# A change to a kernel

A Trainium2 kernel in raw Bass. Each change is traced through the code before it is run; then its result is given, and at the end why.

## The inputs

From the reference program:

~~~python
kernel_name = 'mk_conv_preact_d2_conv_nhwc128_db3f7d'
~~~

The reference program's inputs, by name, type and shape:

~~~text
x: float32 [64, 56, 56, 128]
L0_conv_qkv_w: float32 [128, 384]
L0_conv_qkv_b: float32 [384]
L0_conv_proj_w: float32 [128, 128]
L0_conv_proj_b: float32 [128]
L1_conv_qkv_w: float32 [128, 384]
L1_conv_qkv_b: float32 [384]
L1_conv_proj_w: float32 [128, 128]
L1_conv_proj_b: float32 [128]
L1_conv_bias_table: float32 [169, 4]
~~~

## The kernel

This version passes the check below. Parts that the changes do not touch are left out, as marked.

~~~python
from contextlib import ExitStack
import concourse.bass as bass
from concourse import mybir
F32 = mybir.dt.float32
ACT = mybir.ActivationFunctionType
ALU = mybir.AluOpType
AX = mybir.AxisListType
IMAGES, SIDE, CH = 64, 56, 128
WS, SHIFT, HEADS, GROUPS = 7, 3, 4, 32
HD = CH // HEADS
N = WS * WS
WPAD = 64
WINS = SIDE // WS
PAIRS = WINS // 2
STRIPS = SIDE // WS
TOK = WINS * N
PITCH = SIDE + SHIFT
ROWS_STRIP = WS * PITCH
IMG = PITCH * PITCH
RING = 3
TOTAL = IMAGES * STRIPS
LAG = 2 * STRIPS
LEAD = 2 * STRIPS
JT = 4
PT = TOK // JT
VW = HD + 1
GN_EPS = 1e-5
TABLE_SIDE = 2 * WS - 1
SCALE = {"A": float(CH) ** -0.5, "B": float(HD) ** -0.5}
STEPS = 2 * TOTAL
ALONE = LAG
HP_ORDER = (1, 0)
SCHEDULE = [(-2, 2, False), (2, ALONE - 2, True), (ALONE - 2, ALONE + 4, False),
# ... lines 34 to 40 left out
        self.n, self.stream, self.strip = n, stream, strip
        self.parity = parity
        self.part = part
# ... lines 44 to 58 left out
def walk(eng, body):
    for lo, hi, looped in SCHEDULE:
        if looped:
            with eng.Fori(0, (hi - lo) // 2) as it:
                for u in (lo, lo + 1):
                    body(*[later(step_at(u + k), it) for k in (-2, -1, 0, 1, 2)])
        else:
            for u in range(lo, hi):
                body(*[step_at(u + k) for k in (-2, -1, 0, 1, 2)])
def at_least(eng, sem, value):
    if not isinstance(value, int) or value > 0:
        eng.wait_ge(sem, value)
def when(eng, value, wanted, body):
    if isinstance(value, int):
        if value == wanted:
            body()
    else:
        with eng.If(value == wanted):
            body()
def ring_at(eng, strip):
    r = strip % (RING * STRIPS)
    gap = IMG - STRIPS * ROWS_STRIP
    if isinstance(strip, int):
        return r * ROWS_STRIP + (r // STRIPS) * gap
    r = eng.snap(r)
    return eng.snap(r * ROWS_STRIP + (r >> 3) * gap).with_bounds(min_val=0, max_val=RING * IMG - gap - ROWS_STRIP)
def rows(ring, off, col, width=SIDE, n=WS):
    v = ring[:, bass.ds(off + col, (n - 1) * PITCH + width)]
    return bass.AP(v.tensor, v.offset, [v.ap[0], [PITCH, n], [1, width]])
X_MEAN, X_VAR = 0, 1
X1_CHAN, X1_MEAN, X1_VAR = 0, 3, 5
def at_time(eng, step, phase, body):
    if step is None or not step.leads:
        return
    if isinstance(step.g, int):
        if STRIPS <= step.g < TOTAL + STRIPS:
            when(eng, step.g % STRIPS, phase, body)
    elif step.part == 1:
        when(eng, step.g & (STRIPS - 1), phase, body)
    else:
        when(eng, step.g, phase + (STRIPS if step.part == 0 else TOTAL), body)
def window_attention_layers(nc, x, qkv_w, qkv_b, proj_w, proj_b, bias_rev, mask, ident_in, group_in, out):
    with ExitStack() as ctx:
        ctx.enter_context(nc.allow_non_contiguous_dma("small loads of biases and the relative bias table"))
        def sb(name, shape):
            return ctx.enter_context(nc.sbuf_tensor(name, shape, F32))
        def sem(name):
            return ctx.enter_context(nc.semaphore(name))
        score_banks = ctx.enter_context(nc.psum_tensor("score_banks", [128, HEADS, 512], F32))
        q_bank, k_bank = [ctx.enter_context(nc.psum_tensor(f"{b}_bank", [128, 512], F32)) for b in ("q", "k")]
        o_banks = ctx.enter_context(nc.psum_tensor("o_banks", [128, 2, 512], F32))
        y_bank = k_bank
        v_bank, ot_bank = o_banks[:, 0, :], o_banks[:, 1, :]
        o_groups = o_banks[:, :, 0:HEADS * 2 * VW].rearrange("p b (g v) -> p b g v", v=VW)
        swap_bank = score_banks[:, 2, :]
        stat_col = swap_bank[:, 508:509]
        ident = sb("ident", [128, 128])
        group_avg = sb("group_avg", [128, 128])
        w_qkv = {s: sb(f"w_qkv_{s}", [CH, 3 * CH]) for s in "AB"}
        w_proj = {s: sb(f"w_proj_{s}", [CH, CH]) for s in "AB"}
        b_qkv = {s: sb(f"b_qkv_{s}", [CH, 3]) for s in "AB"}
        b_proj = {s: sb(f"b_proj_{s}", [CH, 1]) for s in "AB"}
        b_q_scaled = {s: sb(f"b_q_scaled_{s}", [CH, 1]) for s in "AB"}
        mask_tab = sb("mask_tab", [128, 2 * PAIRS * N])
        bias_tab = sb("bias_tab", [128, HEADS * N])
        minus_half = sb("minus_half", [128, 1])
        eps = sb("eps", [128, 1])
        idle_dve = sb("idle_dve", [128, 1])
        zero = sb("zero", [128, 1])
        xr = sb("xr", [128, RING * IMG])
        x1r = sb("x1r", [128, RING * IMG])
# ... lines 130 to 134 left out
        logits = sb("logits", [128, HEADS, PAIRS, N])
        neg_max = sb("neg_max", [128, HEADS, PAIRS])
# ... lines 137 to 144 left out
        bn = {s: sb(f"bn_{s}", [128, STRIPS * 6]) for s in "AB"}
        chan = {s: sb(f"chan_{s}", [128, 2]) for s in "AB"}
        gmean = {s: sb(f"gmean_{s}", [128, 1]) for s in "AB"}
        dev = {s: sb(f"dev_{s}", [128, 1]) for s in "AB"}
        dev2 = {s: sb(f"dev2_{s}", [128, 1]) for s in "AB"}
        spread = {s: sb(f"spread_{s}", [128, 1]) for s in "AB"}
        gvar = {s: sb(f"gvar_{s}", [128, 1]) for s in "AB"}
        grstd = {s: sb(f"grstd_{s}", [128, 1]) for s in "AB"}
        cur_mean = {s: sb(f"cur_mean_{s}", [128, 1]) for s in "AB"}
        cur_rstd = {s: sb(f"cur_rstd_{s}", [128, 1]) for s in "AB"}
# ... lines 155 to 159 left out
        x_swapped = sem("x_swapped")
# ... lines 161 to 167 left out
        scores_done = sem("scores_done")
        biased = sem("biased")
        max_done = sem("max_done")
        shifted = sem("shifted")
        exp_done = sem("exp_done")
# ... lines 173 to 178 left out
        x1_written = sem("x1_written")
        y_swapped, y_staged, y_stored = sem("y_swapped"), sem("y_staged"), sem("y_stored")
        bn_done = {s: sem(f"bn_done_{s}") for s in "AB"}
        chan_done = {s: sem(f"chan_done_{s}") for s in "AB"}
        gmean_mm = {s: sem(f"gmean_mm_{s}") for s in "AB"}
        gmean_out = {s: sem(f"gmean_out_{s}") for s in "AB"}
        spread_out = {s: sem(f"spread_out_{s}") for s in "AB"}
        gvar_mm = {s: sem(f"gvar_mm_{s}") for s in "AB"}
        gvar_out = {s: sem(f"gvar_out_{s}") for s in "AB"}
        pool_step = sem("pool_step")
        stats_cur = {s: sem(f"stats_cur_{s}") for s in "AB"}
        def stat_matmul(pe, s, image):
            at_least(pe, chan_done[s], image + 1)
            nc.tensor.matmul(stat_col, group_avg[:, :], chan[s][:, 0:1], start=True, stop=True)\
                .then_inc(gmean_mm[s], 1)
        def spread_matmul(pe, s, image):
            at_least(pe, spread_out[s], image + 1)
            nc.tensor.matmul(stat_col, group_avg[:, :], spread[s][:, :], start=True, stop=True)\
                .then_inc(gvar_mm[s], 1)
        def mean_copy(act, s, image):
            at_least(act, gmean_mm[s], image + 1)
            nc.scalar.copy(gmean[s][:, :], stat_col).then_inc(gmean_out[s], 1)
        def var_copy(act, s, image):
            at_least(act, gvar_mm[s], image + 1)
            nc.scalar.activation(gvar[s][:, :], stat_col, ACT.Identity, bias=eps[:, :]).then_inc(gvar_out[s], 1)
        def image_before(t):
            return (t >> 3) - 1
        def v_half(step, a):
            src = o_banks[a * WPAD:(a + 1) * WPAD, 0, :].rearrange("p (g h d) -> p g h d", g=4, h=HEADS)
            dst = v_bd[step.parity][a * WPAD:(a + 1) * WPAD].rearrange("p b w h a v -> p (b w) h a v")
            return dst[:, :, :, a, 0:HD], src
        def slot_of(c, parity=0):
            return c % 2 if isinstance(c, int) else parity
        block = ctx.enter_context(nc.Block())
        @block.sync
        def _(sp):
            def chunk(images, k):
                at = k * (TOK * CH)
                return bass.AP(images.tensor, at if isinstance(k, int) else sp.snap(at),
                               [[JT * CH, PT], [1, JT * CH]])
            def load(c, k, slot, swapped):
                src = chunk(x, k)
                if not isinstance(swapped, int):
                    swapped = sp.snap(swapped)
                at_least(sp, x_swapped, swapped)
                sp.dma_start(x_in[slot][:, :], src).then_inc(x_loaded[slot], 16)
            for slot in range(2):
                load(slot, slot, slot, 0)
            sp.dma_start(ident[:, :], ident_in).then_inc(consts_in, 16)
            sp.dma_start(group_avg[:, :], group_in).then_inc(consts_in, 16)
            for s in "AB":
                sp.dma_start(w_qkv[s][:, :], qkv_w[s]).then_inc(consts_in, 16)
                sp.dma_start(w_proj[s][:, :], proj_w[s]).then_inc(consts_in, 16)
                sp.dma_start(b_qkv[s][:, :], qkv_b[s].rearrange("(t p) -> p t", p=CH)).then_inc(consts_in, 16)
                sp.dma_start(b_proj[s][:, :], proj_b[s].rearrange("(p o) -> p o", o=1)).then_inc(consts_in, 16)
            sp.dma_start(mask_tab[:, :], mask).then_inc(consts_in, 16)
            def relative_bias(q):
                first = (WS - 1 - q // WS) * TABLE_SIDE + WS - 1 - q % WS
                src = bass.AP(bias_rev.tensor, bias_rev.offset + first,
                              [[TABLE_SIDE ** 2, 1], [TABLE_SIDE ** 2, HEADS], [TABLE_SIDE, WS], [1, WS]])
                dst = bias_tab[q:q + 1, :].rearrange("p (h a b) -> p h a b", h=HEADS, a=WS)
                sp.dma_start(dst, src).then_inc(bias_in, 16)
            for c in range(2, LEAD + 1):
                load(c, c, c % 2, c - 1)
                if c == 2:
                    sp.wait_ge(buffers_set, 1)
                for q in range((c - 2) * 4, min((c - 1) * 4, N)):
                    relative_bias(q)
            sp.wait_ge(bias_in, N * 16)
            sp.dma_start(bias_tab[WPAD:WPAD + N, :], bias_tab[0:N, :]).then_inc(bias_in, 16)
            def step(before, prev, cur, nxt, after):
                if cur is not None and cur.stream == "A":
                    c = cur.strip + LEAD + 1
                    if isinstance(c, int):
                        if c < TOTAL + LEAD:
                            paired = c < LAG + LEAD
                            load(c, c % TOTAL, c % 2 if paired else 0, c - 1 if paired else c)
                    elif cur.part == 0:
                        load(c, c, 1 - cur.parity, c - 1)
                    else:
                        load(c, c % TOTAL, 0, c)
                if before is not None and before.stream == "B":
                    m = before.strip
                    at_least(sp, y_staged, m + 1)
                    sp.dma_start(chunk(out, m), out_st[:, :]).then_inc(y_stored, 16)
            walk(sp, step)
            sp.wait_ge(y_stored, TOTAL * 16)
        @block.gpsimd
        def _(pool):
            nc.gpsimd.memset(zero[:, :], 0.0)
            nc.gpsimd.memset(minus_half[:, :], -0.5).then_inc(pool_step, 1)
            pool.wait_ge(pool_step, 1)
            def pad_image(ring, img, done, to_low):
                off = img % RING * IMG
                own = SHIFT if to_low else 0
                for r0, c0, n, width, dr, dc in ((own, 0, SIDE, SHIFT, 0, 1), (0, own, SHIFT, SIDE, 1, 0),
                                                 (0, 0, SHIFT, SHIFT, 1, 1)):
                    first = rows(ring, off + r0 * PITCH, c0, width, n)
                    second = rows(ring, off + (r0 + dr * SIDE) * PITCH, c0 + dc * SIDE, width, n)
                    dst, src = (first, second) if to_low else (second, first)
                    nc.gpsimd.tensor_copy(dst, src).then_inc(done, 1)
            def finish_stats(s, img, before):
                pool.wait_ge(gmean_out[s], img + 1)
                nc.gpsimd.tensor_tensor(dev[s][:, :], chan[s][:, 0:1], gmean[s][:, :], ALU.subtract)\
                    .then_inc(pool_step, 1)
                pool.wait_ge(pool_step, before + 1)
                nc.gpsimd.tensor_tensor(dev2[s][:, :], dev[s][:, :], dev[s][:, :], ALU.mult)\
                    .then_inc(pool_step, 1)
                pool.wait_ge(pool_step, before + 2)
                nc.gpsimd.tensor_tensor(spread[s][:, :], dev2[s][:, :], chan[s][:, 1:2], ALU.add)\
                    .then_inc(spread_out[s], 1)
                pool.wait_ge(gvar_out[s], img + 1)
                nc.gpsimd.tensor_tensor(grstd[s][:, :], gvar[s][:, :], minus_half[:, :], ALU.pow)\
                    .then_inc(pool_step, 1)
                pool.wait_ge(pool_step, before + 3)
            def publish(s, normed):
                for to, of in ((cur_mean[s], gmean[s]), (cur_rstd[s], grstd[s])):
                    at_least(pool, norm_done, normed)
                    nc.gpsimd.tensor_tensor(to[:, :], of[:, :], zero[:, :], ALU.add).then_inc(stats_cur[s], 1)
            pool.wait_ge(x_stored, STRIPS)
            pad_image(xr, 0, x_padded, False)
            finish_stats("A", 0, 1)
            publish("A", 0)
            pool.wait_ge(x_stored, 2 * STRIPS)
            pad_image(xr, 1, x_padded, False)
            def image(i, before, a_normed, b_normed):
                finish_stats("A", i + 1, before)
                if b_normed is not None:
                    pool.wait_ge(x1_written, i * STRIPS)
                    pad_image(x1r, i - 1, x1_padded, True)
                    finish_stats("B", i - 1, before + 3)
                publish("A", a_normed)
                if b_normed is not None:
                    publish("B", b_normed)
                pool.wait_ge(x_stored, (i + 3) * STRIPS)
                pad_image(xr, i + 2, x_padded, False)
            image(0, 4, STRIPS, None)
            image(1, 7, 2 * STRIPS, 0)
            with pool.Fori(2, IMAGES) as i:
                image(i, i * 6 + 1, i * 16 - 1, i * 16)
            pool.wait_ge(x1_written, TOTAL)
            pad_image(x1r, IMAGES - 1, x1_padded, True)
            finish_stats("B", IMAGES - 1, IMAGES * 6 + 1)
            publish("B", STEPS - STRIPS)
        @block.scalar
        def _(act):
            act.wait_ge(consts_in, 16 * 11)
            act.wait_ge(buffers_set, 2)
            act.wait_ge(banks_set, 1)
            def store_chunk(c, with_stats, step=None):
                def after_swap(copy, s, image):
                    at_least(act, x_swapped, c + 1)
                    copy(act, s, image)
                if step is not None:
                    at_time(act, step, X1_MEAN, lambda: after_swap(mean_copy, "B", image_before(step.g)))
                    at_time(act, step, X1_VAR, lambda: after_swap(var_copy, "B", image_before(step.g)))
                if with_stats:
                    when(act, c & 7, X_MEAN, lambda: after_swap(mean_copy, "A", image_before(c)))
                    when(act, c & 7, X_VAR, lambda: after_swap(var_copy, "A", image_before(c)))
                dst = rows(xr, ring_at(act, c), 0)
                dst = bass.AP(dst.tensor, dst.offset, [dst.ap[0], [PITCH, WS], [JT, SIDE // JT], [1, JT]])
                src = swap_bank[:, 0:TOK].rearrange("p (j r q) -> p r q j", j=JT, r=WS)
                at_least(act, x_swapped, c + 1)
                nc.scalar.copy(dst, src).then_inc(x_stored, 1)
            def exponentials(st, k):
                at_least(act, shifted, st.n * 2 + k + 1)
                heads = slice(2 * HP_ORDER[k], 2 * HP_ORDER[k] + 2)
                nc.scalar.activation(
                    probs[:, heads].rearrange("p h j k -> p (h j) k")[:, :, 0:N],
                    logits[:, heads].rearrange("p h j k -> p (h j) k"), ACT.Exp).then_inc(exp_done, 1)
            with act.Fori(0, STRIPS) as c:
                store_chunk(c, False)
            with act.Fori(STRIPS, LEAD) as c:
                store_chunk(c, True)
            def step(before, prev, cur, nxt, after):
                if nxt is not None:
                    s = nxt.stream
                    at_least(act, q_done, nxt.n + 1)
                    nc.scalar.activation(q_t[:, :], q_bank[:, 0:TOK], ACT.Identity,
                                         bias=b_q_scaled[s][:, :], scale=SCALE[s]).then_inc(q_copied, 1)
                    at_least(act, k_done, nxt.n + 1)
                    nc.scalar.activation(k_t[:, :], k_bank[:, 0:TOK], ACT.Identity,
                                         bias=b_qkv[s][:, 1:2]).then_inc(k_copied, 1)
                if cur is not None:
                    exponentials(cur, 1)
                if cur is not None and cur.stream == "A":
                    store_chunk(cur.strip + LEAD, True, cur)
                else:
                    at_time(act, cur, X1_MEAN, lambda: mean_copy(act, "B", image_before(cur.g)))
                    at_time(act, cur, X1_VAR, lambda: var_copy(act, "B", image_before(cur.g)))
                if before is not None and before.stream == "B":
                    m = before.strip
                    at_least(act, y_stored, m * 16)
                    at_least(act, y_swapped, m + 1)
                    nc.scalar.copy(out_st[:, :], score_banks[0:PT, 2, :]).then_inc(y_staged, 1)
                if nxt is not None:
                    at_least(act, v_done, nxt.n + 1)
                    nc.scalar.copy(*v_half(nxt, 0)).then_inc(v_copied0, 1)
                if prev is not None:
                    at_least(act, ot_done, prev.n + 1)
                    src = ot_bank.rearrange("p (w q) -> p w q", q=WPAD)[:, :, 0:N]\
                        .rearrange("p w (i j) -> p w i j", j=WS)
                    dst = o_t[:, :].rearrange("p (i w j) -> p w i j", w=WINS, j=WS)
                    nc.scalar.activation(dst, src, ACT.Identity, bias=b_qkv[prev.stream][:, 2:3])\
                        .then_inc(ot_copied, 1)
                if cur is not None:
                    for k, hp in enumerate(HP_ORDER):
                        at_least(act, pt_done, cur.n * 2 + k + 1)
                        src = score_banks[:, hp, :].rearrange("p (b q) -> p b q", q=WPAD)[:, :, 0:N]
                        dst = probs_t[:, hp].rearrange("p a b w q -> p (a b w) q")
                        nc.scalar.copy(dst, src).then_inc(pt_copied, 1)
                if nxt is not None:
                    exponentials(nxt, 0)
            walk(act, step)
        @block.vector
        def _(dve):
# ... lines 395 to 405 left out
            nc.vector.tensor_scalar(b_q_scaled["A"][:, :], b_qkv["A"][:, 0:1], SCALE["A"], None, ALU.mult)
            nc.vector.tensor_scalar(b_q_scaled["B"][:, :], b_qkv["B"][:, 0:1], SCALE["B"], None, ALU.mult)\
# ... lines 408 to 411 left out
            def chunk_stats(c):
                at_least(dve, x_stored, c + 1)
                nc.vector.bn_stats(bn["A"][:, bass.ds((c & 7) * 6, 6)], rows(xr, ring_at(dve, c), 0))\
                    .then_inc(bn_done["A"], 1)
            def channel_stats(s, count):
                at_least(dve, bn_done[s], count)
                nc.vector.memset(idle_dve[:, :], 0.0)
                nc.vector.bn_aggr(chan[s][:, :], bn[s][:, :]).then_inc(chan_done[s], 1)
            for first in (0, STRIPS):
                with dve.Fori(first, first + STRIPS) as c:
                    chunk_stats(c)
                if first == 0:
                    channel_stats("A", STRIPS)
            dve.wait_ge(stats_cur["A"], 2)
            channel_stats("A", 2 * STRIPS)
            def normalise(st):
                s, strip = st.stream, st.strip
                at_least(dve, v_done, st.n - 1)
                img = strip >> 3
                at_least(dve, stats_cur[s], img * 2 + 2)
                at_least(dve, x_padded if s == "A" else x1_padded, img * 3 + 3)
                off = ring_at(dve, strip)
                start = SHIFT * PITCH + SHIFT if s == "A" else 0
                v = rows(xr if s == "A" else x1r, off + start, 0)
                src = bass.AP(v.tensor, v.offset, [v.ap[0], [WS, WINS], [PITCH, WS], [1, WS]])
                dst = xn[st.parity][:, :].rearrange("p (w q) -> p w q", q=WPAD)[:, :, 0:N]\
                    .rearrange("p w (i j) -> p w i j", j=WS)
                nc.vector.tensor_scalar(dst, src, cur_mean[s][:, :], cur_rstd[s][:, :],
                                        ALU.subtract, ALU.mult).then_inc(norm_done, 1)
            def of_heads(hp):
                return slice(2 * hp, 2 * hp + 2)
            def in_bank(hp):
                return score_banks[:, of_heads(hp), 0:PAIRS * N]
            def add_table(st, k):
                hp = HP_ORDER[k]
                n = st.n * 2 + k + 1
                if st.stream == "A":
                    def mask_last():
                        table = mask_tab[:, PAIRS * N:2 * PAIRS * N]
                        table = bass.AP(table.tensor, table.offset, [table.ap[0], [0, 2], [1, PAIRS * N]])
                        at_least(dve, scores_done, n)
                        nc.vector.tensor_tensor(in_bank(hp), in_bank(hp), table, ALU.add).then_inc(biased, 1)
                    def mask_usual():
                        half, cols = slice(WPAD, WPAD + N), slice((PAIRS - 1) * N, PAIRS * N)
                        table = mask_tab[half, cols]
                        table = bass.AP(table.tensor, table.offset, [table.ap[0], [0, 2], [1, N]])
                        bank = score_banks[half, of_heads(hp), cols]
                        at_least(dve, scores_done, n)
                        nc.vector.tensor_tensor(bank, bank, table, ALU.add).then_inc(biased, 1)
                    last = (st.strip & 7) + 1 >> 3
                    when(dve, last, 1, mask_last)
                    when(dve, last, 0, mask_usual)
                else:
                    if k == 0:
                        at_least(dve, bias_in, (N + 1) * 16)
                    table = bias_tab[:, 2 * hp * N:(2 * hp + 2) * N]
                    table = bass.AP(table.tensor, table.offset, [table.ap[0], [N, 2], [0, PAIRS], [1, N]])
                    at_least(dve, scores_done, n)
                    nc.vector.tensor_tensor(logits[:, of_heads(hp)],
                                            in_bank(hp).rearrange("p h (j k) -> p h j k", k=N), table, ALU.add)\
                        .then_inc(biased, 1)
            def scores_of(st, k):
                hp = HP_ORDER[k]
                if st.stream == "A":
                    return in_bank(hp).rearrange("p h (j k) -> p h j k", k=N)
                return logits[:, of_heads(hp)]
            def row_max(st, k):
                n = st.n * 2 + k + 1
                at_least(dve, biased, n)
                nc.vector.tensor_reduce(neg_max[:, of_heads(HP_ORDER[k])], scores_of(st, k), AX.X, ALU.max,
                                        negate=True).then_inc(max_done, 1)
            def subtract_max(st, k):
                n = st.n * 2 + k + 1
                at_least(dve, max_done, n)
                top = neg_max[:, of_heads(HP_ORDER[k])]
                top = bass.AP(top.tensor, top.offset, [top.ap[0], [PAIRS, 2], [1, PAIRS], [0, N]])
                nc.vector.tensor_tensor(logits[:, of_heads(HP_ORDER[k])], scores_of(st, k), top, ALU.add)\
                    .then_inc(shifted, 1)
            def add_residual(st):
                s = st.stream
                off = ring_at(dve, st.strip)
                at_least(dve, y_done, st.n + 1)
                y = y_bank[:, 0:TOK].rearrange("p (i c) -> p i c", i=WS)
                if s == "A":
                    place = off + SHIFT * PITCH
                    nc.vector.scalar_tensor_tensor(
                        rows(x1r, place, SHIFT), y, b_proj[s][:, :], rows(xr, place, SHIFT),
                        ALU.add, ALU.add).then_inc(y_taken, 1)
                else:
                    nc.vector.scalar_tensor_tensor(
                        y_t[:, :].rearrange("p (i c) -> p i c", i=WS), y, b_proj[s][:, :],
                        rows(x1r, off, 0), ALU.add, ALU.add).then_inc(y_taken, 1)
# ... lines 504 to 511 left out
            def scale_outputs(st):
                at_least(dve, sums_safe, st.n + 1)
                nc.vector.reciprocal(inv_sums[:, :, :], sums[:, :, :]).then_inc(sums_inverted, 1)
                at_least(dve, sums_inverted, st.n + 1)
                inv = inv_sums[:, :, :]
                inv = bass.AP(inv.tensor, inv.offset, [inv.ap[0], [2 * HEADS, 2], [1, 2 * HEADS], [0, HD]])
                nc.vector.tensor_tensor(
                    o_sb[:, :, :].rearrange("p (b a) (h d) -> p b (a h) d", b=2, h=HEADS),
                    o_groups[:, :, :, 0:HD], inv, ALU.mult).then_inc(o_scaled, 1)
            def step(before, prev, cur, nxt, after):
                if nxt is not None:
                    at_least(dve, v_done, nxt.n + 1)
                    nc.vector.tensor_copy(*v_half(nxt, 1)).then_inc(v_copied1, 1)
                chunk = cur.strip + LEAD if cur is not None and cur.stream == "A" else None
                if nxt is not None:
                    add_table(nxt, 0)
                if after is not None:
                    normalise(after)
                if nxt is not None:
                    row_max(nxt, 0)
                if chunk is not None:
                    chunk_stats(chunk)
                if nxt is not None:
                    subtract_max(nxt, 0)
                if chunk is not None:
                    when(dve, chunk & 7, STRIPS - 1, lambda: channel_stats("A", chunk + 1))
                if prev is not None:
                    add_residual(prev)
                if cur is not None:
                    clamp_sums(cur)
                if prev is not None and prev.stream == "A":
                    x1_stats(prev)
                if cur is not None:
                    scale_outputs(cur)
                if nxt is not None:
                    add_table(nxt, 1)
                at_time(dve, cur, X1_CHAN, lambda: channel_stats_x1(cur))
                if nxt is not None:
                    row_max(nxt, 1)
                    subtract_max(nxt, 1)
            def channel_stats_x1(cur):
                at_least(dve, x1_written, (cur.g >> 3) * STRIPS)
                nc.vector.memset(idle_dve[:, :], 0.0)
                nc.vector.bn_aggr(chan["B"][:, :], bn["B"][:, :]).then_inc(chan_done["B"], 1)
            walk(dve, step)
        @block.tensor
        def _(pe):
            pe.wait_ge(consts_in, 16 * 11)
            pe.wait_ge(banks_set, 1)
            pe.wait_ge(buffers_set, 2)
            def swap_chunk(c, slot, loaded, with_stats):
                if with_stats:
                    when(pe, c & 7, X_MEAN, lambda: stat_matmul(pe, "A", image_before(c)))
                    when(pe, c & 7, X_VAR, lambda: spread_matmul(pe, "A", image_before(c)))
                at_least(pe, x_loaded[slot], loaded)
                for j in range(JT):
                    last = nc.tensor.transpose(swap_bank[:, j * PT:(j + 1) * PT],
                                               x_in[slot][:, j * CH:(j + 1) * CH], ident[0:PT, 0:PT])
                last.then_inc(x_swapped, 1)
            def first_chunks(half_c):
                for slot in range(2):
                    c = half_c * 2 + slot
                    at_least(pe, x_stored, c)
                    swap_chunk(c, slot, half_c * 16 + 16, not isinstance(c, int))
            first_chunks(0)
            with pe.Fori(1, LEAD // 2) as half_c:
                first_chunks(half_c)
            pe.wait_ge(x_stored, LEAD)
            def scores(hp):
                for win in range(WINS):
                    j, half = place(win)
                    for h in (2 * hp, 2 * hp + 1):
                        last = nc.tensor.matmul(
                            score_banks[half * WPAD:half * WPAD + N, h, j * N:(j + 1) * N],
                            q_t[h * HD:(h + 1) * HD, win * N:(win + 1) * N],
                            k_t[h * HD:(h + 1) * HD, win * N:(win + 1) * N], start=True, stop=True)
                last.then_inc(scores_done, 1)
            def step(before, prev, cur, nxt, after):
                if nxt is not None:
                    w, tokens = w_qkv[nxt.stream], xn[nxt.parity]
                    moving = tokens[:, :].rearrange("p (w q) -> p w q", q=WPAD)[:, :, 0:N]
                    at_least(pe, norm_done, nxt.n + 1)
                    at_least(pe, q_copied, nxt.n)
                    nc.tensor.matmul(q_bank[:, 0:TOK], w[:, 0:CH], moving, start=True, stop=True)\
                        .then_inc(q_done, 1)
                    at_least(pe, y_taken, nxt.n - 2)
                    nc.tensor.matmul(k_bank[:, 0:TOK], w[:, CH:2 * CH], moving, start=True, stop=True)\
                        .then_inc(k_done, 1)
                if cur is not None:
                    image = image_before(cur.g)
                    at_least(pe, shifted, cur.n * 2 + 1)
                    def mean_b():
                        stat_matmul(pe, "B", image)
                        if cur.stream == "B":
                            at_least(pe, gmean_out["B"], image + 1)
                    def var_b():
                        spread_matmul(pe, "B", image)
                        if cur.stream == "B":
                            at_least(pe, gvar_out["B"], image + 1)
                    at_time(pe, cur, X1_MEAN, mean_b)
                    at_time(pe, cur, X1_VAR, var_b)
                if cur is not None and cur.stream == "A":
                    c = cur.strip + LEAD
                    if cur.part == 0:
                        slot = cur.parity
                        loaded = ((c >> 1) + 1) * 16
                    else:
                        slot = 0
                        loaded = (c - (LAG + LEAD) // 2 + 1) * 16
                    swap_chunk(c, slot, loaded, True)
                if before is not None and before.stream == "B":
                    at_least(pe, y_taken, before.n + 1)
                    for j in range(JT):
# ... lines 625 to 662 left out
                    if before is not None and before.stream == "B":
                        at_least(pe, y_staged, before.strip + 1)
                    scores(HP_ORDER[0])
                if prev is not None:
                    at_least(pe, ot_copied, prev.n + 1)
                    nc.tensor.matmul(y_bank[:, 0:TOK], w_proj[prev.stream][:, :], o_t[:, :],
                                     start=True, stop=True).then_inc(y_done, 1)
# ... lines 670 to 687 left out
def kernel(x, L0_conv_qkv_w, L0_conv_qkv_b, L0_conv_proj_w, L0_conv_proj_b,
# ... lines 689 to 698 left out
    for last in range(2):
# ... lines 700 to 714 left out
    d = {k: nc.dram_tensor(f"in_{k}", v.shape, mybir.dt.from_np(v.dtype), kind="ExternalInput").ap()
         for k, v in feeds.items()}
    out = nc.dram_tensor("out", feeds["x"].shape, F32, kind="ExternalOutput").ap()
# ... lines 718 to 724 left out
~~~

## The check

Each version is built for the chip and then run in the instruction-level simulator with its race detector on. The run must end, and the outputs must be finite and agree with the reference within bounds. A version can fail by a data race, a semaphore race, a deadlock, NaN or inf, wrong values, a read of memory that it has not written, or a refusal by the build. The simulator fills memory that was never written with NaN and refuses most reads of bytes that still belong to an earlier tile.

## Change 1, to the kernel above

~~~diff
--- before.py
+++ after.py
@@ -85,18 +85,33 @@
 def rows(ring, off, col, width=SIDE, n=WS):
     v = ring[:, bass.ds(off + col, (n - 1) * PITCH + width)]
     return bass.AP(v.tensor, v.offset, [v.ap[0], [PITCH, n], [1, width]])
-X_MEAN, X_VAR = 0, 1
-X1_CHAN, X1_MEAN, X1_VAR = 0, 3, 5
-def at_time(eng, step, phase, body):
+CHAN, MEAN, VAR = 0, 1, 5
+def at_phase(eng, step, phases, body, first_x=0, order="AB"):
     if step is None or not step.leads:
         return
-    if isinstance(step.g, int):
-        if STRIPS <= step.g < TOTAL + STRIPS:
-            when(eng, step.g % STRIPS, phase, body)
+    g = step.g
+    x_image, x1_image = (g >> 3) + 1, (g >> 3) - 1
+    def both(phase):
+        for s in order:
+            body(phase, s, x_image if s == "A" else x1_image)
+    if isinstance(g, int):
+        if g % STRIPS in phases:
+            for s in order:
+                if s == "A" and first_x <= g < TOTAL:
+                    body(g % STRIPS, "A", x_image)
+                if s == "B" and STRIPS <= g < TOTAL + STRIPS:
+                    body(g % STRIPS, "B", x1_image)
+    elif step.part == 1 and len(phases) == 1:
+        when(eng, g & (STRIPS - 1), phases[0], lambda: both(phases[0]))
     elif step.part == 1:
-        when(eng, step.g & (STRIPS - 1), phase, body)
+        when(eng, g & 3, MEAN & 3, lambda: [when(eng, g & (STRIPS - 1), p, lambda: both(p)) for p in phases])
     else:
-        when(eng, step.g, phase + (STRIPS if step.part == 0 else TOTAL), body)
+        for p in phases:
+            if step.part == 0:
+                when(eng, g, p, lambda: body(p, "A", x_image))
+                when(eng, g, p + STRIPS, lambda: both(p))
+            else:
+                when(eng, g, p + TOTAL, lambda: body(p, "B", x1_image))
 def window_attention_layers(nc, x, qkv_w, qkv_b, proj_w, proj_b, bias_rev, mask, ident_in, group_in, out):
     with ExitStack() as ctx:
         ctx.enter_context(nc.allow_non_contiguous_dma("small loads of biases and the relative bias table"))
@@ -111,7 +126,7 @@
         v_bank, ot_bank = o_banks[:, 0, :], o_banks[:, 1, :]
         o_groups = o_banks[:, :, 0:HEADS * 2 * VW].rearrange("p b (g v) -> p b g v", v=VW)
         swap_bank = score_banks[:, 2, :]
-        stat_col = swap_bank[:, 508:509]
+        stat_col = {"A": q_bank[:, 508:509], "B": q_bank[:, 509:510]}
         ident = sb("ident", [128, 128])
         group_avg = sb("group_avg", [128, 128])
         w_qkv = {s: sb(f"w_qkv_{s}", [CH, 3 * CH]) for s in "AB"}
@@ -123,7 +138,8 @@
         bias_tab = sb("bias_tab", [128, HEADS * N])
         minus_half = sb("minus_half", [128, 1])
         eps = sb("eps", [128, 1])
-        idle_dve = sb("idle_dve", [128, 1])
+        idle_dve = {s: sb(f"idle_dve_{s}", [128, 1]) for s in "AB"}
+        idle_after = {s: sb(f"idle_after_{s}", [128, 1]) for s in "AB"}
         zero = sb("zero", [128, 1])
         xr = sb("xr", [128, RING * IMG])
         x1r = sb("x1r", [128, RING * IMG])
@@ -189,20 +205,22 @@
         stats_cur = {s: sem(f"stats_cur_{s}") for s in "AB"}
         def stat_matmul(pe, s, image):
             at_least(pe, chan_done[s], image + 1)
-            nc.tensor.matmul(stat_col, group_avg[:, :], chan[s][:, 0:1], start=True, stop=True)\
+            nc.tensor.matmul(stat_col[s], group_avg[:, :], chan[s][:, 0:1], start=True, stop=True)\
                 .then_inc(gmean_mm[s], 1)
         def spread_matmul(pe, s, image):
             at_least(pe, spread_out[s], image + 1)
-            nc.tensor.matmul(stat_col, group_avg[:, :], spread[s][:, :], start=True, stop=True)\
+            nc.tensor.matmul(stat_col[s], group_avg[:, :], spread[s][:, :], start=True, stop=True)\
                 .then_inc(gvar_mm[s], 1)
         def mean_copy(act, s, image):
             at_least(act, gmean_mm[s], image + 1)
-            nc.scalar.copy(gmean[s][:, :], stat_col).then_inc(gmean_out[s], 1)
+            nc.scalar.copy(gmean[s][:, :], stat_col[s]).then_inc(gmean_out[s], 1)
         def var_copy(act, s, image):
             at_least(act, gvar_mm[s], image + 1)
-            nc.scalar.activation(gvar[s][:, :], stat_col, ACT.Identity, bias=eps[:, :]).then_inc(gvar_out[s], 1)
-        def image_before(t):
-            return (t >> 3) - 1
+            nc.scalar.activation(gvar[s][:, :], stat_col[s], ACT.Identity, bias=eps[:, :]).then_inc(gvar_out[s], 1)
+        def stat_copy(act):
+            return lambda phase, s, image: (mean_copy if phase == MEAN else var_copy)(act, s, image)
+        def stat_product(pe):
+            return lambda phase, s, image: (stat_matmul if phase == MEAN else spread_matmul)(pe, s, image)
         def v_half(step, a):
             src = o_banks[a * WPAD:(a + 1) * WPAD, 0, :].rearrange("p (g h d) -> p g h d", g=4, h=HEADS)
             dst = v_bd[step.parity][a * WPAD:(a + 1) * WPAD].rearrange("p b w h a v -> p (b w) h a v")
@@ -277,7 +295,7 @@
                     second = rows(ring, off + (r0 + dr * SIDE) * PITCH, c0 + dc * SIDE, width, n)
                     dst, src = (first, second) if to_low else (second, first)
                     nc.gpsimd.tensor_copy(dst, src).then_inc(done, 1)
-            def finish_stats(s, img, before):
+            def spread_of(s, img, before):
                 pool.wait_ge(gmean_out[s], img + 1)
                 nc.gpsimd.tensor_tensor(dev[s][:, :], chan[s][:, 0:1], gmean[s][:, :], ALU.subtract)\
                     .then_inc(pool_step, 1)
@@ -287,26 +305,33 @@
                 pool.wait_ge(pool_step, before + 2)
                 nc.gpsimd.tensor_tensor(spread[s][:, :], dev2[s][:, :], chan[s][:, 1:2], ALU.add)\
                     .then_inc(spread_out[s], 1)
+            def invert(s, img, before):
                 pool.wait_ge(gvar_out[s], img + 1)
                 nc.gpsimd.tensor_tensor(grstd[s][:, :], gvar[s][:, :], minus_half[:, :], ALU.pow)\
                     .then_inc(pool_step, 1)
-                pool.wait_ge(pool_step, before + 3)
+                pool.wait_ge(pool_step, before + 1)
             def publish(s, normed):
                 for to, of in ((cur_mean[s], gmean[s]), (cur_rstd[s], grstd[s])):
                     at_least(pool, norm_done, normed)
                     nc.gpsimd.tensor_tensor(to[:, :], of[:, :], zero[:, :], ALU.add).then_inc(stats_cur[s], 1)
             pool.wait_ge(x_stored, STRIPS)
             pad_image(xr, 0, x_padded, False)
-            finish_stats("A", 0, 1)
+            spread_of("A", 0, 1)
+            invert("A", 0, 3)
             publish("A", 0)
             pool.wait_ge(x_stored, 2 * STRIPS)
             pad_image(xr, 1, x_padded, False)
             def image(i, before, a_normed, b_normed):
-                finish_stats("A", i + 1, before)
-                if b_normed is not None:
+                if b_normed is None:
+                    spread_of("A", i + 1, before)
+                    invert("A", i + 1, before + 2)
+                else:
                     pool.wait_ge(x1_written, i * STRIPS)
                     pad_image(x1r, i - 1, x1_padded, True)
-                    finish_stats("B", i - 1, before + 3)
+                    spread_of("A", i + 1, before)
+                    spread_of("B", i - 1, before + 2)
+                    invert("A", i + 1, before + 4)
+                    invert("B", i - 1, before + 5)
                 publish("A", a_normed)
                 if b_normed is not None:
                     publish("B", b_normed)
@@ -318,25 +343,18 @@
                 image(i, i * 6 + 1, i * 16 - 1, i * 16)
             pool.wait_ge(x1_written, TOTAL)
             pad_image(x1r, IMAGES - 1, x1_padded, True)
-            finish_stats("B", IMAGES - 1, IMAGES * 6 + 1)
+            spread_of("B", IMAGES - 1, IMAGES * 6 + 1)
+            invert("B", IMAGES - 1, IMAGES * 6 + 3)
             publish("B", STEPS - STRIPS)
         @block.scalar
         def _(act):
             act.wait_ge(consts_in, 16 * 11)
             act.wait_ge(buffers_set, 2)
             act.wait_ge(banks_set, 1)
-            def store_chunk(c, with_stats, step=None):
-                def after_swap(copy, s, image):
-                    at_least(act, x_swapped, c + 1)
-                    copy(act, s, image)
-                if step is not None:
-                    at_time(act, step, X1_MEAN, lambda: after_swap(mean_copy, "B", image_before(step.g)))
-                    at_time(act, step, X1_VAR, lambda: after_swap(var_copy, "B", image_before(step.g)))
-                if with_stats:
-                    when(act, c & 7, X_MEAN, lambda: after_swap(mean_copy, "A", image_before(c)))
-                    when(act, c & 7, X_VAR, lambda: after_swap(var_copy, "A", image_before(c)))
+            def place_of(c):
                 dst = rows(xr, ring_at(act, c), 0)
-                dst = bass.AP(dst.tensor, dst.offset, [dst.ap[0], [PITCH, WS], [JT, SIDE // JT], [1, JT]])
+                return bass.AP(dst.tensor, dst.offset, [dst.ap[0], [PITCH, WS], [JT, SIDE // JT], [1, JT]])
+            def store_chunk(c, dst):
                 src = swap_bank[:, 0:TOK].rearrange("p (j r q) -> p r q j", j=JT, r=WS)
                 at_least(act, x_swapped, c + 1)
                 nc.scalar.copy(dst, src).then_inc(x_stored, 1)
@@ -347,10 +365,14 @@
                     probs[:, heads].rearrange("p h j k -> p (h j) k")[:, :, 0:N],
                     logits[:, heads].rearrange("p h j k -> p (h j) k"), ACT.Exp).then_inc(exp_done, 1)
             with act.Fori(0, STRIPS) as c:
-                store_chunk(c, False)
+                store_chunk(c, place_of(c))
             with act.Fori(STRIPS, LEAD) as c:
-                store_chunk(c, True)
+                when(act, c, STRIPS + MEAN, lambda: mean_copy(act, "A", 0))
+                when(act, c, STRIPS + VAR, lambda: var_copy(act, "A", 0))
+                store_chunk(c, place_of(c))
             def step(before, prev, cur, nxt, after):
+                if cur is not None and cur.stream == "A":
+                    chunk_place = place_of(cur.strip + LEAD)
                 if nxt is not None:
                     s = nxt.stream
                     at_least(act, q_done, nxt.n + 1)
@@ -362,10 +384,7 @@
                 if cur is not None:
                     exponentials(cur, 1)
                 if cur is not None and cur.stream == "A":
-                    store_chunk(cur.strip + LEAD, True, cur)
-                else:
-                    at_time(act, cur, X1_MEAN, lambda: mean_copy(act, "B", image_before(cur.g)))
-                    at_time(act, cur, X1_VAR, lambda: var_copy(act, "B", image_before(cur.g)))
+                    store_chunk(cur.strip + LEAD, chunk_place)
                 if before is not None and before.stream == "B":
                     m = before.strip
                     at_least(act, y_stored, m * 16)
@@ -387,6 +406,7 @@
                         src = score_banks[:, hp, :].rearrange("p (b q) -> p b q", q=WPAD)[:, :, 0:N]
                         dst = probs_t[:, hp].rearrange("p a b w q -> p (a b w) q")
                         nc.scalar.copy(dst, src).then_inc(pt_copied, 1)
+                at_phase(act, cur, (MEAN, VAR), stat_copy(act), order="BA")
                 if nxt is not None:
                     exponentials(nxt, 0)
             walk(act, step)
@@ -413,17 +433,19 @@
                 at_least(dve, x_stored, c + 1)
                 nc.vector.bn_stats(bn["A"][:, bass.ds((c & 7) * 6, 6)], rows(xr, ring_at(dve, c), 0))\
                     .then_inc(bn_done["A"], 1)
-            def channel_stats(s, count):
-                at_least(dve, bn_done[s], count)
-                nc.vector.memset(idle_dve[:, :], 0.0)
+            def channel_stats(s, count, done):
+                at_least(dve, bn_done[s] if s == "A" else x1_written, count)
+                nc.vector.memset(idle_dve[s][:, :], 0.0)
                 nc.vector.bn_aggr(chan[s][:, :], bn[s][:, :]).then_inc(chan_done[s], 1)
+                at_least(dve, chan_done[s], done)
+                nc.vector.memset(idle_after[s][:, :], 0.0)
             for first in (0, STRIPS):
                 with dve.Fori(first, first + STRIPS) as c:
                     chunk_stats(c)
                 if first == 0:
-                    channel_stats("A", STRIPS)
+                    channel_stats("A", STRIPS, 1)
             dve.wait_ge(stats_cur["A"], 2)
-            channel_stats("A", 2 * STRIPS)
+            channel_stats("A", 2 * STRIPS, 2)
             def normalise(st):
                 s, strip = st.stream, st.strip
                 at_least(dve, v_done, st.n - 1)
@@ -446,21 +468,12 @@
                 hp = HP_ORDER[k]
                 n = st.n * 2 + k + 1
                 if st.stream == "A":
-                    def mask_last():
-                        table = mask_tab[:, PAIRS * N:2 * PAIRS * N]
-                        table = bass.AP(table.tensor, table.offset, [table.ap[0], [0, 2], [1, PAIRS * N]])
-                        at_least(dve, scores_done, n)
-                        nc.vector.tensor_tensor(in_bank(hp), in_bank(hp), table, ALU.add).then_inc(biased, 1)
-                    def mask_usual():
-                        half, cols = slice(WPAD, WPAD + N), slice((PAIRS - 1) * N, PAIRS * N)
-                        table = mask_tab[half, cols]
-                        table = bass.AP(table.tensor, table.offset, [table.ap[0], [0, 2], [1, N]])
-                        bank = score_banks[half, of_heads(hp), cols]
-                        at_least(dve, scores_done, n)
-                        nc.vector.tensor_tensor(bank, bank, table, ALU.add).then_inc(biased, 1)
                     last = (st.strip & 7) + 1 >> 3
-                    when(dve, last, 1, mask_last)
-                    when(dve, last, 0, mask_usual)
+                    table = mask_tab[:, bass.ds(last * (PAIRS * N), PAIRS * N)]
+                    table = bass.AP(table.tensor, table.offset, [table.ap[0], [0, 2], [1, PAIRS * N]])
+                    at_least(dve, scores_done, n)
+                    nc.vector.tensor_tensor(logits[:, of_heads(hp)].rearrange("p h j k -> p h (j k)"),
+                                            in_bank(hp), table, ALU.add).then_inc(biased, 1)
                 else:
                     if k == 0:
                         at_least(dve, bias_in, (N + 1) * 16)
@@ -470,22 +483,17 @@
                     nc.vector.tensor_tensor(logits[:, of_heads(hp)],
                                             in_bank(hp).rearrange("p h (j k) -> p h j k", k=N), table, ALU.add)\
                         .then_inc(biased, 1)
-            def scores_of(st, k):
-                hp = HP_ORDER[k]
-                if st.stream == "A":
-                    return in_bank(hp).rearrange("p h (j k) -> p h j k", k=N)
-                return logits[:, of_heads(hp)]
             def row_max(st, k):
                 n = st.n * 2 + k + 1
                 at_least(dve, biased, n)
-                nc.vector.tensor_reduce(neg_max[:, of_heads(HP_ORDER[k])], scores_of(st, k), AX.X, ALU.max,
+                nc.vector.tensor_reduce(neg_max[:, of_heads(HP_ORDER[k])], logits[:, of_heads(HP_ORDER[k])], AX.X, ALU.max,
                                         negate=True).then_inc(max_done, 1)
             def subtract_max(st, k):
                 n = st.n * 2 + k + 1
                 at_least(dve, max_done, n)
                 top = neg_max[:, of_heads(HP_ORDER[k])]
                 top = bass.AP(top.tensor, top.offset, [top.ap[0], [PAIRS, 2], [1, PAIRS], [0, N]])
-                nc.vector.tensor_tensor(logits[:, of_heads(HP_ORDER[k])], scores_of(st, k), top, ALU.add)\
+                nc.vector.tensor_tensor(logits[:, of_heads(HP_ORDER[k])], logits[:, of_heads(HP_ORDER[k])], top, ALU.add)\
                     .then_inc(shifted, 1)
             def add_residual(st):
                 s = st.stream
@@ -529,12 +537,8 @@
                     normalise(after)
                 if nxt is not None:
                     row_max(nxt, 0)
-                if chunk is not None:
-                    chunk_stats(chunk)
                 if nxt is not None:
                     subtract_max(nxt, 0)
-                if chunk is not None:
-                    when(dve, chunk & 7, STRIPS - 1, lambda: channel_stats("A", chunk + 1))
                 if prev is not None:
                     add_residual(prev)
                 if cur is not None:
@@ -545,24 +549,20 @@
                     scale_outputs(cur)
                 if nxt is not None:
                     add_table(nxt, 1)
-                at_time(dve, cur, X1_CHAN, lambda: channel_stats_x1(cur))
+                at_phase(dve, cur, (CHAN,), lambda phase, s, image: channel_stats(
+                    s, (image + 1) * STRIPS, image + 1), first_x=STRIPS)
+                if chunk is not None:
+                    chunk_stats(chunk)
                 if nxt is not None:
                     row_max(nxt, 1)
                     subtract_max(nxt, 1)
-            def channel_stats_x1(cur):
-                at_least(dve, x1_written, (cur.g >> 3) * STRIPS)
-                nc.vector.memset(idle_dve[:, :], 0.0)
-                nc.vector.bn_aggr(chan["B"][:, :], bn["B"][:, :]).then_inc(chan_done["B"], 1)
             walk(dve, step)
         @block.tensor
         def _(pe):
             pe.wait_ge(consts_in, 16 * 11)
             pe.wait_ge(banks_set, 1)
             pe.wait_ge(buffers_set, 2)
-            def swap_chunk(c, slot, loaded, with_stats):
-                if with_stats:
-                    when(pe, c & 7, X_MEAN, lambda: stat_matmul(pe, "A", image_before(c)))
-                    when(pe, c & 7, X_VAR, lambda: spread_matmul(pe, "A", image_before(c)))
+            def swap_chunk(c, slot, loaded):
                 at_least(pe, x_loaded[slot], loaded)
                 for j in range(JT):
                     last = nc.tensor.transpose(swap_bank[:, j * PT:(j + 1) * PT],
@@ -572,7 +572,10 @@
                 for slot in range(2):
                     c = half_c * 2 + slot
                     at_least(pe, x_stored, c)
-                    swap_chunk(c, slot, half_c * 16 + 16, not isinstance(c, int))
+                    if not isinstance(c, int):
+                        when(pe, c, STRIPS + MEAN, lambda: stat_matmul(pe, "A", 0))
+                        when(pe, c, STRIPS + VAR, lambda: spread_matmul(pe, "A", 0))
+                    swap_chunk(c, slot, half_c * 16 + 16)
             first_chunks(0)
             with pe.Fori(1, LEAD // 2) as half_c:
                 first_chunks(half_c)
@@ -592,24 +595,15 @@
                     moving = tokens[:, :].rearrange("p (w q) -> p w q", q=WPAD)[:, :, 0:N]
                     at_least(pe, norm_done, nxt.n + 1)
                     at_least(pe, q_copied, nxt.n)
+                    if cur is not None:
+                        at_least(pe, exp_done, cur.n * 2 + 1)
                     nc.tensor.matmul(q_bank[:, 0:TOK], w[:, 0:CH], moving, start=True, stop=True)\
                         .then_inc(q_done, 1)
                     at_least(pe, y_taken, nxt.n - 2)
                     nc.tensor.matmul(k_bank[:, 0:TOK], w[:, CH:2 * CH], moving, start=True, stop=True)\
                         .then_inc(k_done, 1)
                 if cur is not None:
-                    image = image_before(cur.g)
                     at_least(pe, shifted, cur.n * 2 + 1)
-                    def mean_b():
-                        stat_matmul(pe, "B", image)
-                        if cur.stream == "B":
-                            at_least(pe, gmean_out["B"], image + 1)
-                    def var_b():
-                        spread_matmul(pe, "B", image)
-                        if cur.stream == "B":
-                            at_least(pe, gvar_out["B"], image + 1)
-                    at_time(pe, cur, X1_MEAN, mean_b)
-                    at_time(pe, cur, X1_VAR, var_b)
                 if cur is not None and cur.stream == "A":
                     c = cur.strip + LEAD
                     if cur.part == 0:
@@ -618,7 +612,7 @@
                     else:
                         slot = 0
                         loaded = (c - (LAG + LEAD) // 2 + 1) * 16
-                    swap_chunk(c, slot, loaded, True)
+                    swap_chunk(c, slot, loaded)
                 if before is not None and before.stream == "B":
                     at_least(pe, y_taken, before.n + 1)
                     for j in range(JT):
@@ -663,6 +657,7 @@
                     if before is not None and before.stream == "B":
                         at_least(pe, y_staged, before.strip + 1)
                     scores(HP_ORDER[0])
+                at_phase(pe, cur, (MEAN, VAR), stat_product(pe))
                 if prev is not None:
                     at_least(pe, ot_copied, prev.n + 1)
                     nc.tensor.matmul(y_bank[:, 0:TOK], w_proj[prev.stream][:, :], o_t[:, :],
~~~

### Trace

1. Hunks in order.
- `at_time` becomes `at_phase`, with `CHAN, MEAN, VAR = 0, 1, 5` and both streams served in one step.
- `stat_col` leaves bank 2 of `score_banks` for `q_bank` columns 508 (A) and 509 (B).
- `idle_dve` and a new `idle_after` exist per stream.
- Pool: `finish_stats` splits into `spread_of` and `invert`; the x1r pad moves ahead of the A spread.
- ACT: `store_chunk` loses its statistics, `place_of` is computed early, stat copies sit before `exponentials(nxt, 0)` in order "BA".
- DVE: `channel_stats` takes `done`; the A mask add writes `logits` in one instruction with a dynamic table offset; max and subtract read `logits`; `chunk_stats` moves later.
- PE: a new `exp_done` wait precedes the q matmul; stat products follow `scores(HP_ORDER[0])`.
- Partly left out: `__init__`, `clamp_sums`, `kernel`, `later`, `place`, `step`, `step_at`, `x1_stats`; none is guessed at.

2. Does `at_phase` call each image once? For integer g, MEAN at g=1 gives A image `(1>>3)+1` = 1. The loop over steps 2..13 has part 0: `when(eng, g, p)` fires A at g=5; `p + STRIPS` fires both at 9 and 13, with A image 2 and B image 0. In part 1, `g & 3 == MEAN & 3` admits 1 and 5 modulo 8, and the inner test picks the phase. At g=505 A gets image 64 and B image 62. The tail gives B image 63 at 513 and 517, A being shut off by `first_x <= g < TOTAL` or by the part branch. The lambdas run at once, so the loop variable p is not stale. Counts are sound.

3. CHAN on DVE. The prologue does A images 0 and 1 with `done` 1 and 2. At g=0, `first_x=STRIPS` blocks A. At g=8, image 2 waits `bn_done["A"]` >= 24; chunks 16..23 were measured at g=0..7, and `chunk_stats(24)` comes after. The third increment meets `done` = 3. At g=504 the count is 520 and the last chunk so far is 519, so 520 are there. For B at g=8 the wait is `x1_written` >= 8, equal to the former `(cur.g >> 3) * STRIPS`.

4. Could `chunk_stats` overwrite bn slot 0 under a running `bn_aggr`? `at_least(dve, chan_done[s], done)` lies between, so completion is waited for, not mere issue.

5. Pool counts. The second memset leaves 1. `spread_of("A", 0, 1)` goes to 3, `invert("A", 0, 3)` to 4. `image(0, 4)`: 6, then 7. `image(1, 7)`: A spread 9, B spread 11, A invert 12, B invert 13. `image(2)` expects 2*6+1 = 13. The tail starts at 385, spread reaches 387 = IMAGES*6+3, invert 388. Every wait names a value that only its own producer completes.

6. Does the prologue lock? PE at c=9 waits `chan_done["A"]` >= 1, which needs eight stored chunks; `at_least(pe, x_stored, c)` has already required nine. ACT at c=9 copies the mean before storing chunk 9, and PE issues the matmul before swapping chunk 9. Pool then raises `spread_out`, and c=13 takes the variance likewise. No cycle.

7. Bank collision in `q_bank`: can ACT read one column while PE writes the other? PE issues A then B; ACT, in order "BA", waits for B's matmul first. The Trainium skill on TensorE states that matmuls complete in program order, so A's write is over before either read. With one stream only, one write precedes one read.

8. ACT's q copy against the stat write: PE reaches the stat products after `scores(HP_ORDER[0])`, which consumes `q_t`. The wait on `q_copied` is expected in the left-out part, but a printed line fixes only the older bound `at_least(pe, q_copied, nxt.n)`. The scores cannot be right without a wait for this copy, and that code is unaltered. No printed line contradicts it.

9. The next q matmul against the stat reads. PE waits `exp_done` >= `cur.n * 2 + 1`, the increment of `exponentials(cur, 0)`, issued in the previous step right after the stat copies. ScalarE is strict FIFO by the Trainium skill's PSUM page, so the copies precede that increment. The first q matmul has no cur, but follows `pe.wait_ge(x_stored, LEAD)`, after ACT's c=13 copy. Closed by those two waits.

10. Does start=True on B's column spoil A's? The Trainium skill's PSUM page says the bits are cleared, not data. Each result is one matmul with no accumulation, so column 508 survives.

11. Does the new `exp_done` wait make a cycle? ACT's earlier step needs stat matmuls, P transposes and scores, all on PE's earlier step. PE's MEAN needs `chan_done` from a step with smaller g; VAR needs `spread_out`, fed by the MEAN copy four g earlier. Pool before that needs, in `image(1)`, `x1_written` >= 8, reached about g=8. No same-step loop arises, nor with the y matmul placed behind the stat products.

12. Is publication in time? VAR at g=13; A strip 16 is normalised at cur=14 and waits `stats_cur` 6; publish waits `norm_done` 16, met by strip 15 at cur=13, early in DVE's step. For image 0, VAR at g=5, publish waits 8, met at cur=5. In the tail, VAR at g=517 (step 1013), publish waits 1016, met by step 1015's normalise at cur 1013. All progress.

13. `chan`, `gmean` and `gvar` reuse: the next A write to `chan` at g=16 follows DVE's own `stats_cur` wait at cur=14, raised after Pool's reads. For B the normalise of step 17 at cur=15 waits `stats_cur["B"]` before g=16. Ordered.

14. Mask. `last` is 0 or 1, so the offset is 0 or 196, inside 392 columns. The old usual case used only partitions 64..112 of the last pair; now the whole first table is added. Its other entries are filled in left-out lines, while `sp.dma_start(mask_tab[:, :], mask)` writes all of it and `mask_last` already read all 128 partitions of the second half. Operands are PSUM plus one SBUF input, the form B uses.

15. Is `logits` free when A now writes it earlier? The write waits `scores_done` n. For k=0, PE waited `exp_done` cur.n*2+1 before those scores, so the earlier read of heads 2 and 3 is over. For k=1 the scores into banks 0 and 1 follow the P transposes, as stream B's identical write requires; that wait is left out. `biased` rises once per k, matching n, and `max_done` and `shifted` are unchanged.

16. Removed waits: `gmean_out`/`gvar_out` on PE guarded bank 2, where no stat now lands. `after_swap` guarded the same bank. `store_chunk` keeps `x_swapped`. SBUF grows by three [128, 1] tensors, and the idle writes stay on DVE.

17. Weighing: no fault was met. The riskiest access is the stat column in `q_bank`, closed by `at_least(pe, exp_done, cur.n * 2 + 1)` with the "BA" copy order. The residual doubt is the unseen fill of the usual mask. The version is expected to pass.

Verdict before the run: it passes the check (chance of passing: 84 in 100).

### Result

The version passed the check.

## Why change 1 passed

A near version failed with a data race:

~~~text
PsumBankConflict: PSUM bank conflict (core 0): Activation READ(q_bank) and the earlier PE WRITE(q_bank) both use PSUM bank 4, partitions 0-31, and nothing orders them: the earlier instruction is PE instruction #780 and engine Activation is only synchronized with PE instructions through #779.
Prior Instruction I-3057 :  PE Matmult wait:S[chan_done_B]>=R[PE_tmp_3050] out=[dt.float32@q_bank_set+509:[[512, 128], [1, 1]]] in=[dt.float32@chan_B_set:[[2, 128], [1, 1]], dt.float32@group_avg_set:[[128, 128], [1, 128]]] start_tensor_calc=True stop_tensor_calc=True tile_size=(128, 128) tile_position=(0, 0)  update:S[gmean_mm_B]++1
[cut]
~~~

From that version to this one:

~~~diff
--- before.py
+++ after.py
@@ -87,5 +87,5 @@
     return bass.AP(v.tensor, v.offset, [v.ap[0], [PITCH, n], [1, width]])
 CHAN, MEAN, VAR = 0, 1, 5
-def at_phase(eng, step, phases, body, first_x=0):
+def at_phase(eng, step, phases, body, first_x=0, order="AB"):
     if step is None or not step.leads:
         return
@@ -93,12 +93,13 @@
     x_image, x1_image = (g >> 3) + 1, (g >> 3) - 1
     def both(phase):
-        body(phase, "A", x_image)
-        body(phase, "B", x1_image)
+        for s in order:
+            body(phase, s, x_image if s == "A" else x1_image)
     if isinstance(g, int):
         if g % STRIPS in phases:
-            if first_x <= g < TOTAL:
-                body(g % STRIPS, "A", x_image)
-            if STRIPS <= g < TOTAL + STRIPS:
-                body(g % STRIPS, "B", x1_image)
+            for s in order:
+                if s == "A" and first_x <= g < TOTAL:
+                    body(g % STRIPS, "A", x_image)
+                if s == "B" and STRIPS <= g < TOTAL + STRIPS:
+                    body(g % STRIPS, "B", x1_image)
     elif step.part == 1 and len(phases) == 1:
         when(eng, g & (STRIPS - 1), phases[0], lambda: both(phases[0]))
@@ -406,5 +407,5 @@
                         dst = probs_t[:, hp].rearrange("p a b w q -> p (a b w) q")
                         nc.scalar.copy(dst, src).then_inc(pt_copied, 1)
-                at_phase(act, cur, (MEAN, VAR), stat_copy(act))
+                at_phase(act, cur, (MEAN, VAR), stat_copy(act), order="BA")
                 if nxt is not None:
                     exponentials(nxt, 0)
~~~

The easiest place to break is the pair of statistic columns, since both lie in one PSUM bank: `"A": q_bank[:, 508:509], "B": q_bank[:, 509:510]`. When both streams fall due in one step, PE issues the A matmul, then the B matmul.

In the near version ACT also took A first. `mean_copy` for A waits only on `gmean_mm["A"]`, so its read of column 508 could run while PE wrote column 509. The message shows this: the prior instruction, I-3057 (PE #780), writes `q_bank_set+509` and updates `gmean_mm_B`, while Activation is synchronized only through #779, which is likely the A matmul. The ACT instruction is cut, but likely that A copy.

The line that differs is `at_phase(act, cur, (MEAN, VAR), stat_copy(act), order="BA")`. ACT now waits for B's matmul first. The Trainium skill's TensorE page says matmuls complete in program order, so A's write is over too, and neither read meets a PE write.

The next q matmul is held by `at_least(pe, exp_done, cur.n * 2 + 1)`, raised by an exponential that ACT issues after those copies.

The deciding rule, bank rather than column, comes from the message and the Trainium skill's PSUM page, which measures such a collision as a real error. How this version runs on a chip is not run.

The trace in hindsight. The forecast was right. Step 7 decided it, by taking the "BA" order together with in-order matmul completion; step 9 closed the other side with the `exp_done` wait. Step 12's "image 0" fits only Pool's call `image(0, 4, STRIPS, None)`: the variance taken at g=5 is that of A image 1.

Step 8 rested on a left-out line, the expected `q_copied` wait before the scores. Step 14 rested on the unprinted mask fill, step 15 on the unprinted wait before the k=1 scores, and the step numbers of steps 12 and 13 on the left-out `step_at`. In the simulator the result settles these doubts: no race was reported and the values agreed.

Recounted and confirmed: the Pool totals 13, 385, 387 and 388, the 520 chunks at g=504, and the publish waits of 16 and 1016.

To carry over. When results of two matmuls are moved into one PSUM bank and quadrant, check that the reader waits for the later matmul before reading either column, or that PE waits for the read before issuing the later matmul, because a wait on the first alone leaves the second write unordered with the read.
